# A change to a kernel

A Trainium2 kernel in raw Bass for eight cores. Each change is traced through the code before it is run; then its result is given, and at the end why.

## The inputs

The reference program's inputs, by name, type and shape, before any split over the cores:

~~~text
L0_attn_hidden_states: float32 [4, 2048, 4096]
L0_attn_Wq: float32 [4096, 4096]
L0_attn_Wk: float32 [4096, 1024]
L0_attn_Wv: float32 [4096, 1024]
L0_attn_Wo: float32 [4096, 4096]
L0_ffn_gate_qweight: int32 [4096, 1376]
L0_ffn_gate_scales: float32 [32, 11008]
L0_ffn_gate_qzeros: int32 [32, 1376]
L0_ffn_up_qweight: int32 [4096, 1376]
L0_ffn_up_scales: float32 [32, 11008]
L0_ffn_up_qzeros: int32 [32, 1376]
L0_ffn_down_qweight: int32 [11008, 512]
L0_ffn_down_scales: float32 [86, 4096]
L0_ffn_down_qzeros: int32 [86, 512]
~~~

## The kernel

This version passes the check below. Parts that the changes do not touch are left out, as marked.

~~~python
import numpy as np
from contextlib import ExitStack
import concourse.bass as bass
import concourse.mybir as mybir
from concourse.bass_utils import run_bass_kernel_spmd
F32 = mybir.dt.float32
BF16 = mybir.dt.bfloat16
I32 = mybir.dt.int32
I16 = mybir.dt.int16
ALU = mybir.AluOpType
AF = mybir.ActivationFunctionType
AX = mybir.AxisListType
# ... lines 13 to 17 left out
GN = 16.0
THETA = 10000.0
EPS = 1e-5
NEG = -30000.0
SCALE = float(1.0 / np.sqrt(np.float64(D)))
GROUPS = ([("V", 0, False), ("K", 0, False), ("K", 1, False), ("V", 1, False),
# ... lines 24 to 26 left out
TILES = ([(g, t) for t0 in (0, 4) for g in (0, 1) for t in range(t0, t0 + 4)]
         + [(g, t) for g in range(2, len(GROUPS)) for t in range(8)])
NT = len(TILES)
RING = 13
TILES += [(g, t) for g in range(len(GROUPS), len(GROUPS) + 8) for t in range(8)]
K_LIST = [i for i in range(NT) if GROUPS[TILES[i][0]][0] == "K"]
V_LIST = [i for i in range(NT) if GROUPS[TILES[i][0]][0] == "V"]
Q_LIST = [i for i in range(NT) if GROUPS[TILES[i][0]][0] == "Q"]
E_LIST = [i for i in range(NT) if GROUPS[TILES[i][0]][0] != "V"]
KT_LIST = [i for i in K_LIST if GROUPS[TILES[i][0]][2] or TILES[i][1] == 7]
KN = {i: n for n, i in enumerate(K_LIST)}
VN = {i: n for n, i in enumerate(V_LIST)}
QN = {i: n for n, i in enumerate(Q_LIST)}
EN = {i: n for n, i in enumerate(E_LIST)}
KTN = {i: n for n, i in enumerate(KT_LIST)}
BN = {i: n + 1 for n, i in enumerate(i for i in range(NT) if i not in QN)}
NB = len(BN)
ST_SLOT = {i: 15 + n if n < 8 else i + 1 for n, i in enumerate(V_LIST[:16])}
NG = len(GROUPS) + 8
NLY = 11
GU = ([(f, h) for h in range(2) for f in range(2)]
      + [(f, h) for f in range(2, NF) for h in range(2)])
UO = {fh: u for u, fh in enumerate(GU)}
# ... lines 50 to 63 left out
HP = [(0, 8), (8, 16), (16, 24), (24, 32), (32, 35), (35, 40), (40, 48), (48, 51), (51, 56), (56, 64),
      (64, 72), (72, 80), (80, 86)]
def ring_use(n):
    return n // RING + (1 if n % RING >= 8 else 0)
# ... lines 68 to 73 left out
def build_program():
    nc = bass.Bass("TRN2", target_bir_lowering=False)
    es = ExitStack()
    def din(name, shape, dty):
        return nc.dram_tensor(name, shape, dty, kind="ExternalInput").ap()
    def dint(name, shape, dty):
        return nc.dram_tensor(name, shape, dty, kind="Internal").ap()
    x_pre = din("x_pre", [2, 128, 32, 512], F32)
    x_main = din("x_main", [2, 128, 32, 512], F32)
    x_res = din("x_res", [8, 8, 128, 512], F32)
    wqkv = din("wqkv", [12, 128, 32, 512], F32)
    wo_t = din("wo_t", [8, 128, 32, 512], F32)
    pk_t = din("pk_t", [NF, 128, 2, 33, 16], I32)
    ss_t = din("ss_t", [NF, 128, 2, 128], F32)
# ... lines 88 to 94 stand in the diff
    c_cos = din("c_cos", [128, 9, 64], F32)
    c_sin = din("c_sin", [128, 9, 64], F32)
    out = nc.dram_tensor("out", [M, 4096], F32, kind="ExternalOutput").ap()
    e_sp = dint("e_sp", [2, 2, 8, 512], F32)
    o_sp = dint("o_sp", [7, 2, 128, 4, 512], BF16)
# ... lines 100 to 102 left out
    BASE = 16512
    XT, RG, R2, WW = BASE, BASE + 65536, BASE + 118784, BASE + 184320
    def sb(name, shape, dty, off):
        return nc.alloc_sbuf_tensor_at(name, shape, dty, offset=off)
# ... lines 107 to 120 left out
    ring = [sb(f"ring{i}", [128, 4, 512], BF16, RG + 4096 * i) for i in range(RING)]
    ly = ([sb(f"ly{i}", [128, 512], F32, R2 + 58368 + 2048 * i) for i in range(3)]
          + [sb(f"ly{i}", [128, 512], F32, WW + 23808 + 2048 * (i - 3)) for i in range(3, 5)]
          + [sb(f"ly{i}", [128, 512], F32, RG + 40960 + 2048 * (i - 5)) for i in range(5, NLY)])
# ... lines 125 to 130 left out
    eG = sb("eG", [128, 8, 512], BF16, R2 + 25088)
# ... lines 132 to 143 left out
    ws = [sb(f"ws{i}", [128, 66, 128], BF16, R2 + 16896 * i) for i in range(3)]
    ws.append(sb("ws3", [128, 66, 128], BF16, RG))
    pk = [sb(f"pk{i}", [128, 2, 33, 16], I32, R2 + 50688 + 4224 * i) for i in range(2)]
    wd = [sb(f"wd{i}", [128, 4, 8, 128], BF16, R2 + 35840 + 8192 * i) for i in range(3)]
    wd.append(sb("wd3", [128, 4, 8, 128], BF16, WW + 6912))
# ... lines 149 to 155 stand in the diff
    el = sb("el", [128, 2, 2, 4, 8], F32, WW + 3072)
    stat = sb("stat", [128, 6, 2, 4], F32, WW + 3584)
    skTh = sb("skTh", [128, 8, 64], BF16, WW + 3840)
    vh = sb("vh", [128, 2, 512], BF16, WW + 4864)
    cos = sb("cos", [128, 9, 64], F32, WW + 6912)
    sin = sb("sin", [128, 9, 64], F32, WW + 9216)
    sqr = [sb(f"sqr{i}", [128, 512], BF16, WW + 11520 + 1024 * i) for i in range(2)]
# ... lines 163 to 168 stand in the diff
    junk2 = [sb(f"junk2{i}", [128, 512], BF16, WW + 19712 + 1024 * i) for i in range(4)]
    Y = [sb(f"Y{i}", [128, 512], F32, WW + 15616 + 2048 * i) for i in range(4)]
    ss = [sb(f"ss{i}", [128, 2, 128], F32, WW + 3840 + 1024 * i) for i in range(2)]
    hst = [sb(f"hst{i}", [128, 512], BF16, WW + 6912 + 1024 * i) for i in range(4)]
    SG = [sb(f"SG{i}", [128, 512], F32, WW + 11520 + 2048 * i) for i in range(2)]
    dss = [sb(f"dss{i}", [128, 7, 128], BF16, WW + 19712 + 1792 * i) for i in range(2)]
    X1 = ([sb(f"X1{i}", [128, 512], F32, WW + 15616 + 2048 * i) for i in range(2)]
          + [sb(f"X1{i}", [128, 512], F32, WW + 23808 + 2048 * (i - 2)) for i in range(2, 4)])
    st = sb("st", [128, 2, 8, 8], F32, WW + 27904)
    lnp = [sb(f"lnp{i}", [128, 8, 7], F32, WW + 3072 + 256 * i) for i in range(2)]
    ps = es.enter_context(nc.psum_tensor("ps", [128, 8, 512], F32))
    def bank(i):
        return ps[:, i, :]
# ... lines 182 to 189 stand in the diff
    pe_T, pe_S, pe_PB, pe_VB, pe_O = (sem(n) for n in ("pe_T", "pe_S", "pe_PB", "pe_VB", "pe_O"))
# ... lines 191 to 196 stand in the diff
    dv_dpk, dv_wd, dv_y2, dv_st2, dv_out = (sem(n) for n in ("dv_dpk", "dv_wd", "dv_y2", "dv_st2", "dv_out"))
    ac_step, ac_e, ac_l, ac_enG, ac_G = (sem(n) for n in ("ac_step", "ac_e", "ac_l", "ac_enG", "ac_G"))
    ac_se, ac_qT, ac_PTp, ac_Sb = (sem(n) for n in ("ac_se", "ac_qT", "ac_PTp", "ac_Sb"))
    ac_O, ac_sq, ac_row, ac_te, ac_sg, ac_x1, ac_sq2, ac_out = (
        sem(n) for n in ("ac_O", "ac_sq", "ac_row", "ac_te", "ac_sg", "ac_x1", "ac_sq2", "ac_out"))
    ac_st, ac_st2 = sem("ac_st"), sem("ac_st2")
    d_c, d_cb = sem("d_c"), sem("d_cb")
    d_xp = [sem(f"d_xp{i}") for i in range(8)]
    d_xq = [sem(f"d_xq{i}") for i in range(4)]
    d_xm1 = [sem(f"d_xm1{i}") for i in range(8)]
    d_ring = [sem(f"d_ring{i}") for i in range(RING)]
    d_elst, d_el = sem("d_elst"), [sem(f"d_el{i}") for i in range(4)]
    d_ost = [sem("d_ost0"), sem("d_ost1")]
    d_oT = [sem("d_oT0"), sem("d_oT1")]
    d_xr = [sem("d_xr0"), sem("d_xr1")]
    d_yst = [sem(f"d_yst{i}") for i in range(4)]
# ... lines 213 to 219 stand in the diff
    d_out0, d_out1 = sem("d_out0"), sem("d_out1")
    def hb_at(k0, k1):
        b, at = (0, 0) if k0 < 35 else ((1, 35) if k0 < 51 else (2, 51))
        return hb[b][:, k0 - at:k1 - at, :]
    def kind(i):
        return GROUPS[TILES[i][0]][0] if 0 <= i < NT else None
# ... lines 226 to 229 left out
    def tok(i):
        return TILES[i][1]
    def el_before(i):
        kv = col(i)
        if tok(i) == 0:
            return el[:, 0, kv // 4, kv % 4, 7:8]
# ... lines 236 to 248 stand in the diff
            for j in range(4 * c, 4 * c + 4):
                if i >= NT:
                    x = oT[tt // 4][:, c, tt % 4, (j % 4) * 128:(j % 4 + 1) * 128]
                else:
                    x = (xt if main(i) else xp)[tt // 4][:, j, (tt % 4) * 128:(tt % 4 + 1) * 128]
                mm = t.matmul(bank(b), x, w_[:, j % 4, :], start=(j == 0), stop=(j == 31))
            return mm
        def dense(i):
            g, tt = TILES[i]
# ... lines 258 to 266 stand in the diff
                if tt == 0:
                    n = 8 * g + c
                    t.wait_ge(d_ring[n % RING], 16 * ring_use(n))
                if i == 32:
                    t.wait_ge(d_xp[c], 32)
                elif i == 36:
                    t.wait_ge(d_xm1[c], 32)
                if i in (NT, NT + 4) and c == 0:
                    t.wait_ge(d_oT[tt // 4], 112)
                if NT <= i < NT + 8 and c == 7:
                    t.wait_ge(ac_O, 57 + tt)
                mm = dense_mm(i, c, i % 2)
                if i >= 8 * NG - 4 and c % 2 == 0:
                    row_quarter(4 * (i - 8 * NG + 4) + c // 2)
                if c == 7:
                    mm.then_inc(pe_dense, 1)
                elif tt == 7:
                    mm.then_inc(pe_w, 1)
        def key_transposes(i):
            n = KTN[i]
            src = ko if main(i) else None
            t.wait_ge(d_cb, 64)
# ... lines 289 to 291 left out
            if main(i):
                t.wait_ge(dv_ko, KN[i] + 1)
# ... lines 294 to 296 left out
            for h in range(4):
                mm = t.transpose(TBb[:, 512 + h * 128:512 + (h + 1) * 128],
                                 sqr[i % 2][:, h * 128:(h + 1) * 128], ident[:])
                if src is not None:
                    mm = t.transpose(TBb[:, h * 128:(h + 1) * 128],
                                     src[:, tok(i), h * 128:(h + 1) * 128], ident[:])
            mm.then_inc(pe_KT, 1)
        def state_sum(i):
            n, tt = VN[i], tok(i)
            t.wait_ge(dv_ko, n + 1)
            t.wait_ge(ac_G, 4)
            t.wait_ge(dv_bank, BN[i])
# ... lines 309 to 311 left out
            for h in range(4):
                mm = t.matmul(ps[:, 6, h * 128:(h + 1) * 128], ko_p[:, tt, h * 128:(h + 1) * 128],
                              v_[:, h * 128:(h + 1) * 128], start=True, stop=True)
            mm.then_inc(pe_D, 1)
        def q_transposes(i):
# ... lines 317 to 322 left out
            for h in range(4):
                mm = t.transpose(TBb[:, 512 + h * 128:512 + (h + 1) * 128],
                                 sqr[i % 2][:, h * 128:(h + 1) * 128], ident[:])
            for h in range(4):
                mm = t.transpose(TBb[:, h * 128:(h + 1) * 128],
                                 qtr[i % 2][:, h * 128:(h + 1) * 128], ident[:])
            mm.then_inc(pe_T, 1)
        def scores(i):
            n, tt = QN[i], tok(i)
            if n % 32 == 0:
                t.wait_ge(dv_halo, col(i) // 4 + 1)
                t.wait_ge(ac_G, 16 + 8 * (col(i) // 4 + 1))
# ... lines 335 to 339 left out
            for h in range(4):
                mm = t.matmul(ps[:, 3 + h // 2, (h % 2) * 192:(h % 2 + 1) * 192],
                              sqT[n % 2][:, h * 128:(h + 1) * 128],
                              skT[:, col(i) % 4, tt * 128:tt * 128 + 192], start=True, stop=True)
            mm.then_inc(pe_S, 1)
        def weights_T(i):
# ... lines 346 to 348 left out
            for h in range(4):
                mm = t.matmul(ps[:, 5, h * 128:(h + 1) * 128], Pm[n % 2][:, h, 128:256], ident[:],
                              start=False, stop=True, skip_group_check=True)
            mm.then_inc(pe_PB, 1)
            for h in range(4):
                mm = t.matmul(ps[:, 6, h * 64:(h + 1) * 64], Pm[n % 2][:, h, 0:128], ident[:, 0:64],
                              start=True, stop=True)
            if tt < 7:
                if n // 8 * 7 + tt:
                    t.wait_ge(dv_T, n // 8 * 7 + tt)
                mm = t.matmul(ps[:, 4, 384:512], ko[:, tt, kv * 128:(kv + 1) * 128],
                              vv[:, tt, kv * 128:(kv + 1) * 128], start=True, stop=True)
            mm.then_inc(pe_VB, 1)
# ... lines 362 to 372 left out
        def post(i):
            if kind(i - 4) == "Q":
                outputs(i - 4)
            if kind(i - 3) == "Q":
                weights_T(i - 3)
            if kind(i - 2) == "Q":
# ... lines 379 to 385 left out
            if kind(i - 1) == "K" and i > 12:
                gsum(i - 1)
            if kind(i - 1) == "Q":
                q_transposes(i - 1)
        def row_quarter(n):
# ... lines 391 to 397 left out
            for j in range(8):
                mm = t.transpose(tb[:, j * 128:(j + 1) * 128],
                                 xrow[r % 4][:].rearrange("t a b -> t (a b)")
                                 .rearrange("t (p j) -> t j p", j=32)[:, 8 * q + j, :], ident[:])
            mm.then_inc(pe_x1, 1)
        for c in range(8):
            t.wait_ge(d_xp[c], 16)
            t.wait_ge(d_xm1[c], 16)
            for i in range(8):
                if i == 4:
                    t.wait_ge(d_ring[(8 + c) % RING], 16)
                mm = dense_mm(i, c, i)
                if c == 7:
                    mm.then_inc(pe_dense, 1)
        for c in range(8):
            if c % 2 == 0:
                t.wait_ge(d_xq[c // 2], 16)
            for i in range(8, 12):
                if c == 0:
                    t.wait_ge(dv_bank, BN[i - 8])
                mm = dense_mm(i, c, i - 8)
# ... lines 419 to 431 stand in the diff
            b = 2 * ((u + 1) % 4)
            t.wait_ge(dv_ws, f + 1)
            if u < 3:
                t.wait_ge(dv_te, (8, 15, 16)[u])
                t.wait_ge(ac_te, (8, 15, 16)[u])
            elif u == 3:
                t.wait_ge(dv_bank, NB + 64)
            for mat in range(2):
# ... lines 440 to 444 left out
                for kt in range(32):
                    if u == 0 and kt % 4 == 2:
                        row_quarter(16 + 8 * mat + kt // 4)
                    mm = t.matmul(bank(b + mat), ws[f % 4][:, mat * 33 + kt, :], x1T[half][:, kt, :],
                                  start=(kt == 0), stop=(kt == 31))
                mm.then_inc(pe_gu, 1)
        def down_mm(G, tt, c, kt):
            return t.matmul(bank(down_bank(G, tt)), hb_at(kt, kt + 1)[:, 0, tt * 128:(tt + 1) * 128],
                            wd[(11 * G + c) % 4][:, :, kt - CH[c][0], :], start=(kt == 0), stop=(kt == NF - 1))
        for G in range(16):
            for c, (k0, k1) in enumerate(CH):
                q = 11 * G + c
                if G == 15 and c >= 8:
                    continue
                t.wait_ge(d_wd[q % 4], 16 * (q // 4 + 1))
                for kt in range(k0, k1):
# ... lines 461 to 467 stand in the diff
                        elif kt == 0:
                            t.wait_ge(dv_y2, 4 * (G - 2) + tt + 1)
                        mm = down_mm(G, tt, c, kt)
                        if kt == NF - 1:
                            mm.then_inc(pe_dn, 1)
                        elif kt == k1 - 1 and tt == 3:
                            mm.then_inc(pe_wd, 1)
        for tt in range(4):
            for c in range(8, 11):
# ... lines 477 to 479 left out
                for kt in range(*CH[c]):
                    mm = down_mm(15, tt, c, kt)
            mm.then_inc(pe_dn, 1)
    def dve_program(v):
        step = Count()
        def heads(b):
            return bank(b).rearrange("p (h d) -> p h d", h=4)
        def stat_of(what, i):
            return stat[:, what, i % 2, :]
        def negmax(i):
            v.wait_ge(pe_dense, i + 1)
            return v.tensor_reduce(out=stat_of(0, i), in_=heads(bank_of(i)), axis=AX.X, op=ALU.max, negate=True)
        def rope_products(i):
            Ab, Bb = (A_m, B_m) if main(i) else (A_p, B_p)
            tt = tok(i) if main(i) else 8
            src = heads(bank_of(i))
# ... lines 496 to 502 stand in the diff
                                   op0=ALU.mult, op1=ALU.mult)
            return v.tensor_tensor(out=dst[:, :, 64:128], in0=src[:, :, 0:64], in1=sn, op=ALU.mult)
        def rope_sum(i):
            Ab, Bb = (A_m, B_m) if main(i) else (A_p, B_p)
            return v.tensor_tensor(out=sqr[i % 2][:], in0=Ab[:], in1=Bb[:], op=ALU.add)
        def k_front(i):
            if i not in KTN:
                negmax(i).then_inc(dv_nm, 1)
                return
            negmax(i)
            if KTN[i]:
                v.wait_ge(dv_sk, KTN[i])
            rope_products(i).then_inc(dv_nm, 1)
        def k_gate(i):
            if i in KTN:
                n = KTN[i]
                if n >= 2:
                    v.wait_ge(pe_KT, n - 1)
                v.wait_ge(dv_nm, EN[i] + 1)
                rope_sum(i).then_inc(dv_sk, 1)
# ... lines 523 to 528 stand in the diff
            v.reciprocal(out=stat_of(2, i), in_=stat_of(1, i)).then_inc(dv_step, 1)
            step.next()
            v.wait_ge(ac_enG, n + 1)
            v.wait_ge(dv_step, step.n)
            dst = ko if main(i) else ko_p
            if 8 <= n < 16:
                v.wait_ge(pe_D, n - 7)
            for h in range(4):
                s = slice(h * 128, (h + 1) * 128)
                ins = v.scalar_tensor_tensor(out=dst[:, tok(i), s], in0=ek[i % 2][:, s],
                                             scalar=stat[:, 2, i % 2, h:h + 1], in1=ga[i % 2][:, s],
                                             op0=ALU.mult, op1=ALU.mult)
            ins.then_inc(dv_ko, 1)
        def k_evac(i):
# ... lines 543 to 546 left out
            if main(i):
                v.tensor_copy(out=koT[:, :, tok(i) * 128:(tok(i) + 1) * 128], in_=dec)
                v.tensor_copy(out=skT[:, :, 64 + tok(i) * 128:64 + (tok(i) + 1) * 128],
# ... lines 550 to 558 left out
        def v_evac(i):
            n, tt = VN[i], tok(i)
            v.wait_ge(pe_dense, i + 1)
            if main(i):
                if n == 24:
                    v.wait_ge(pe_O, 32)
                dst = vv[:, tt, :]
            elif tt == 7:
                dst = vh[:, n // 8, :]
            else:
                if n >= 8:
                    v.wait_ge(pe_D, n - 1)
                dst = vr[n if n < 8 else n % 2][:]
            v.tensor_scalar(out=dst, in0=bank(bank_of(i)), scalar1=0.5, scalar2=0.0,
                            op0=ALU.mult, op1=ALU.add).then_inc(dv_bank, 1)
        def pre_state(i):
# ... lines 575 to 581 left out
            for h in range(4):
                ins = v.scalar_tensor_tensor(out=Ts[:, kc * 4 + h, :], in0=Ts[:, kc * 4 + h, :],
# ... lines 584 to 586 left out
            ins.then_inc(dv_Tp, 1)
        def s_mask(i):
# ... lines 589 to 593 left out
            for b in range(2):
                ins = v.scalar_tensor_tensor(
                    out=sws[:, 2 * b:2 * b + 2, :].rearrange("p h c -> p (h c)"),
                    in0=ps[:, 3 + b, 0:384], scalar=SCALE, in1=mk[:], op0=ALU.mult, op1=ALU.add)
            ins.then_inc(dv_step, 1)
# ... lines 599 to 603 left out
        def s_norm(i):
# ... lines 605 to 608 left out
            for h in range(4):
                ins = v.tensor_scalar(out=Pm[n % 2][:, h, 64:256], in0=Pm[n % 2][:, h, 64:256],
                                      scalar1=stat[:, 5, i % 2, h:h + 1], scalar2=0.0,
                                      op0=ALU.mult, op1=ALU.add)
            ins.then_inc(dv_P, 1)
# ... lines 614 to 621 left out
        def q_sum(i):
            n = QN[i]
            if n >= 2:
                v.wait_ge(pe_T, n - 1)
            v.wait_ge(dv_nm, EN[i] + 1)
            rope_sum(i).then_inc(dv_sq, 1)
        def q_norm(i):
            n = QN[i]
            kv = col(i) % 4
            v.wait_ge(ac_e, EN[i] + 1)
            v.reciprocal(out=stat_of(2, i), in_=stat_of(1, i)).then_inc(dv_step, 1)
            v.wait_ge(dv_step, step.next())
            v.wait_ge(ac_G, 16 + 8 * (col(i) // 4 + 1))
            for h in range(4):
                s = slice(h * 128, (h + 1) * 128)
                ins = v.scalar_tensor_tensor(out=qtr[i % 2][:, s], in0=ek[i % 2][:, s],
                                             scalar=stat[:, 2, i % 2, h:h + 1],
                                             in1=eG[:, tok(i), kv * 128:(kv + 1) * 128],
                                             op0=ALU.mult, op1=ALU.mult)
            ins.then_inc(dv_q, 1)
        def state(i):
# ... lines 643 to 646 left out
            if tok(i):
                v.wait_ge(dv_T, n // 8 * 7 + tok(i))
# ... lines 649 to 652 left out
        def q_slot(i):
            at = None
            if kind(i - 2) == "Q":
                at = s_mask(i - 2)
            if kind(i) == "Q":
# ... lines 658 to 660 left out
            if kind(i) == "Q":
                if QN[i]:
                    v.wait_ge(dv_sq, QN[i])
                rope_products(i).then_inc(dv_nm, 1)
            if kind(i - 3) == "Q":
# ... lines 666 to 668 left out
            if kind(i) == "Q":
                q_sum(i)
                q_norm(i)
            if kind(i - 3) == "Q" and tok(i - 3) < 7:
                state(i - 3)
        v_evac(0)
        v_evac(1)
        v_evac(2)
# ... lines 677 to 691 stand in the diff
        for i in range(12, NT):
            if kind(i) == "V":
                v_evac(i)
            if kind(i) == "K":
                k_front(i)
            q_slot(i)
            if kind(i - 1) == "K" and i > 12:
# ... lines 699 to 704 stand in the diff
                if ST_SLOT[k] == i:
                    pre_state(k)
            if i == 34:
                v.wait_ge(d_cb, 64)
                halo(0)
                for b in range(2):
                    ins = v.memset(Pm[b][:, :, 0:64], 0.0)
            if i == 84:
                halo(1)
        def dq(f, p):
            b, z = f % 4, f % 2
            w16 = ws[b][:].bitcast(I16)
            if p < 4:
# ... lines 718 to 725 left out
                ins = v.tensor_scalar(out=w16[:, :, p * 32:(p + 1) * 32],
# ... lines 727 to 729 left out
                if p == 3:
                    ins.then_inc(dv_pk, 1)
            elif p < 6:
                m = p - 4
                v.wait_ge(dv_pk, f + 1)
                v.tensor_tensor(out=w16[:, m * 33:m * 33 + 32, :], in0=w16[:, m * 33:m * 33 + 32, :],
                                in1=w16[:, m * 33 + 32, :].unsqueeze(1).broadcast_to([128, 32, 128]),
                                op=ALU.subtract).then_inc(dv_step, 1)
                step.next()
            else:
# ... lines 740 to 743 left out
                ins = v.tensor_tensor(out=ws[b][:, j0:j0 + 16, :], in0=w16[:, j0:j0 + 16, :],
                                      in1=ss[z][:, m, :].unsqueeze(1).broadcast_to([128, 16, 128]),
                                      op=ALU.mult)
                if p == 9:
                    ins.then_inc(dv_ws, 1)
# ... lines 749 to 758 left out
        def row_pieces(r):
# ... lines 760 to 762 left out
            for g in (0, 2, 4, 5, 6):
                n = 7 * r + g
                v.wait_ge(d_ly[n % NLY], 16 * (n // NLY + 1))
                ins = v.tensor_scalar(out=xrow[r % 4][:, 4 * g:4 * g + 4, :].rearrange("p a b -> p (a b)"),
                                      in0=ly[n % NLY][:], scalar1=lnp[0][:, r, 2:3],
                                      scalar2=lnp[0][:, r, 4:5], op0=ALU.add, op1=ALU.mult)
            ins.then_inc(dv_row, 1)
# ... lines 770 to 775 left out
        for b in range(2):
            ins = v.memset(lnp[b][:, :, 6:7], EPS)
        ins.then_inc(dv_eps, 1)
        for w in range(64):
            i = NT + w
            if w < 4:
                q_slot(i)
            v.wait_ge(pe_dense, i + 1)
            v.wait_ge(d_xr[w % 2], 16 * (w // 2 + 1))
            if w >= 4:
                v.wait_ge(d_yst[w % 4], 16 * (w // 4))
# ... lines 787 to 793 stand in the diff
                v.wait_ge(ac_O, 64)
                v.wait_ge(d_ost[0], 16 * 28)
                v.wait_ge(d_ost[1], 16 * 28)
            if 8 <= w < 28:
# ... lines 798 to 805 left out
        def h_mult(u):
# ... lines 807 to 810 left out
            v.tensor_tensor(out=hst[u % 4][:], in0=bank(2 * ((u + 1) % 4) + 1), in1=SG[u % 2][:],
                            op=ALU.mult).then_inc(dv_h, 1)
        def dq_down(k):
# ... lines 814 to 821 left out
            for p in range(4):
                ins = v.tensor_scalar(out=w16[:, :, p * 32:(p + 1) * 32], in0=dpk[b][:].bitcast(I16),
                                      scalar1=4 * p, scalar2=15,
                                      op0=ALU.logical_shift_right, op1=ALU.bitwise_and)
            ins.then_inc(dv_dpk, 1)
            v.wait_ge(dv_dpk, k + 1)
            for s, (k0, k1) in enumerate(SEG):
                ins = v.tensor_tensor(out=w16[:, k0:k1, :], in0=w16[:, k0:k1, :],
                                      in1=w16[:, 86 + s, :].unsqueeze(1).broadcast_to([128, k1 - k0, 128]),
                                      op=ALU.subtract)
            ins.then_inc(dv_step, 1)
            v.wait_ge(dv_step, step.next())
            v.wait_ge(d_dss[b], 16 * (k // 2 + 1))
            for s, (k0, k1) in enumerate(SEG):
                ins = v.tensor_tensor(out=wst[:, k0:k1, :], in0=w16[:, k0:k1, :],
                                      in1=dss[b][:, s, :].unsqueeze(1).broadcast_to([128, k1 - k0, 128]),
                                      op=ALU.mult)
            ins.then_inc(dv_wd, 1)
# ... lines 840 to 861 left out
        for z in range(64):
            G, tt = z // 4, z % 4
# ... lines 864 to 867 left out
            v.tensor_tensor(out=yrow[tt][:, 512 * (G % 8):512 * (G % 8) + 512], in0=bank(down_bank(G, tt)),
                            in1=X1[tt][:], op=ALU.add).then_inc(dv_y2, 1)
            if G == 15:
                row_var(1, 4 + tt, dv_st2, ac_sq2)
                out_rows(4 + tt)
            elif z == 31:
                for r in range(4):
                    row_var(1, r, dv_st2, ac_sq2)
# ... lines 876 to 892 stand in the diff
            a.wait_ge(ac_step, step.next())
# ... lines 894 to 911 stand in the diff
            if n < 56:
                if n >= 2:
                    a.wait_ge(d_ost[n % 2], 16 * (n // 2))
                dst = ost[n % 2][:]
            else:
                if tt >= 4:
                    a.wait_ge(pe_dense, NT)
                dst = oT[tt // 4][:, 7, tt % 4, :]
            a.activation(out=dst, in_=bank(7), func=AF.Copy).then_inc(ac_O, 1)
        def q_evac(i):
            n = QN[i]
            a.wait_ge(pe_T, n + 1)
            if n >= 2:
                a.wait_ge(pe_S, n - 1)
            a.activation(out=sqT[n % 2][:], in_=TBb[:, 512:1024], func=AF.Copy)
            if n >= 3:
                a.wait_ge(pe_O, n - 2)
            a.activation(out=qT[n % 3][:], in_=TBb[:, 0:512], func=AF.Copy).then_inc(ac_qT, 1)
        def s_exps(i):
# ... lines 931 to 934 left out
            for h in range(4):
                ins = a.activation(out=Pm[n % 2][:, h, 64:256], in_=sws[:, h, :], func=AF.Exp,
                                   bias=stat[:, 3, i % 2, h:h + 1], scale=1.0,
                                   accum_out=stat[:, 4, i % 2, h:h + 1])
            ins.then_inc(ac_se, 1)
        def prev_evac(i):
# ... lines 941 to 944 left out
            a.activation(out=PTp[n % 2][:], in_=ps[:, 6, 0:256].rearrange("p (h q) -> p h q", h=4),
                         func=AF.Copy).then_inc(ac_PTp, 1)
        def state_bf(i):
# ... lines 948 to 953 left out
            if tok(i):
                a.wait_ge(dv_T, n // 8 * 7 + tok(i))
            a.activation(out=Sb[n % 2][:], in_=Ts[:, kv, :], func=AF.Identity,
                         scale=el_before(i)).then_inc(ac_Sb, 1)
        def q_slot(i):
            if kind(i - 4) == "Q":
                o_evac(i - 4)
            if kind(i - 1) == "Q":
                q_evac(i - 1)
            if kind(i - 2) == "Q":
                s_exps(i - 2)
            if kind(i) == "Q":
                exps(i)
            if kind(i - 3) == "Q":
# ... lines 968 to 987 stand in the diff
            a.activation(out=junk[k % 2][:], in_=src, func=AF.Identity, scale=1.0 / HID,
                         accum_out=st[:, 0, r, g:g + 1])
            a.activation(out=junk[2 + k % 2][:], in_=src, func=AF.Square, scale=1.0 / 64,
                         accum_out=st[:, 1, r, g:g + 1]).then_inc(done, 1)
        def row_std(p, r, var, done):
            z = lnp[p]
            a.wait_ge(var, r + 1)
            a.activation(out=z[:, r, 4:5], in_=z[:, r, 3:4], func=AF.Ln, bias=z[:, r, 6:7],
                         scale=1.0).then_inc(ac_step, 1)
            a.wait_ge(ac_step, step.next())
            a.activation(out=z[:, r, 4:5], in_=z[:, r, 4:5], func=AF.Exp, scale=-0.5).then_inc(ac_step, 1)
            a.wait_ge(ac_step, step.next())
            a.activation(out=z[:, r, 5:6], in_=z[:, r, 2:3], func=AF.Identity,
                         scale=z[:, r, 4:5]).then_inc(done, 1)
        def row_pieces(r):
# ... lines 1003 to 1005 left out
            for g in (1, 3, 7):
                n = 7 * r + g
                if g < 7:
                    a.wait_ge(d_ly[n % NLY], 16 * (n // NLY + 1))
                ins = a.activation(out=xrow[r % 4][:, 4 * g:4 * g + 4, :].rearrange("p a b -> p (a b)"),
                                   in_=Y[r % 4][:] if g == 7 else ly[n % NLY][:], func=AF.Identity,
                                   scale=lnp[0][:, r, 4:5], bias=lnp[0][:, r, 5:6])
            ins.then_inc(ac_row, 1)
        def row_evac(r):
            for q in (1, 3):
                a.wait_ge(pe_x1, 4 * r + q + 1)
                a.activation(out=x1T[r // 4][:, 8 * q:8 * q + 8, r % 4 * 128:(r % 4 + 1) * 128],
                             in_=ps[:, 4 + q, :].bitcast(BF16).rearrange("p (j t) -> p j t", j=8),
                             func=AF.Copy).then_inc(ac_te, 1)
        for w in range(64):
            if w < 4:
                q_slot(NT + w)
            a.wait_ge(dv_bank, NB + w + 1)
            sums(Y[w % 4][:], junk, w, w % 8, w // 8, ac_sq)
# ... lines 1025 to 1033 left out
        for u in range(len(GU)):
# ... lines 1035 to 1037 left out
            a.activation(out=SG[u % 2][:], in_=bank(2 * ((u + 1) % 4)), func=AF.Silu).then_inc(ac_sg, 1)
        def residual(z):
            G, tt = z // 4, z % 4
            r = 4 * (G // 8) + tt
            a.wait_ge(d_x1[tt], 16 * (G + 1))
            a.activation(out=X1[tt][:], in_=X1[tt][:], func=AF.Identity,
                         scale=lnp[0][:, r, 4:5], bias=lnp[0][:, r, 5:6]).then_inc(ac_x1, 1)
        def out_rows(r):
            row_std(1, r, dv_st2, ac_st2)
            a.wait_ge(ac_st2, r + 1)
            for j in range(2, 4):
                y_ = yrow[r % 4][:, 1024 * j:1024 * j + 1024]
                a.activation(out=y_, in_=y_, func=AF.Identity, scale=lnp[1][:, r, 4:5],
# ... lines 1051 to 1053 left out
        for z in range(64):
            G, tt = z // 4, z % 4
            a.wait_ge(dv_y2, z + 1)
            sums(yrow[tt][:, 512 * (G % 8):512 * (G % 8) + 512], junk2, z, 4 * (G // 8) + tt, G % 8, ac_sq2)
            if G < 15:
                residual(z + 4)
            if G == 15:
                out_rows(4 + tt)
            elif z == 31:
                for r in range(4):
                    out_rows(r)
    def pool_program(g):
        def w_chunk(n):
            c = n % 8
            if n >= 8 + RING:
                g.wait_ge(pe_w if (n - RING) % 8 < 7 else pe_dense, w_freed(n - RING))
            g.dma_start(out=ring[n % RING][:] if n >= 8 else first_w[c][:],
                        in_=(wqkv[SLAB_OF[n // 8]] if n < NT else wo_t[n // 8 - 16])[:, 4 * c:4 * c + 4, :]
                        ).then_inc(d_ring[n % RING] if n >= 8 else d_xm1[c], 16)
        def w_freed(n):
            return (n // 8 - 1) * 7 + n % 8 + 1 if n % 8 < 7 else n // 8 * 8 + 8
        def m_chunk(half, c):
            g.dma_start(out=xt[half][:, 4 * c:4 * c + 4, :],
                        in_=x_main[half][:, 4 * c:4 * c + 4, :]).then_inc(d_xm1[c] if half else d_xp[c], 16)
        for c in range(8):
            g.dma_start(out=xp[0][:, 4 * c:4 * c + 4, :],
# ... lines 1080 to 1090 stand in the diff
                g.wait_ge(pe_dense, 12)
                for c in range(4):
                    m_chunk(0, c)
            elif n == 25:
                for c in range(4, 8):
                    m_chunk(0, c)
            elif n == 34:
# ... lines 1098 to 1100 left out
            elif n == 44:
                g.wait_ge(dv_Tp, 16)
                g.wait_ge(ac_G, 16)
# ... lines 1104 to 1117 left out
        for z in range(64):
            G, tt = z // 4, z % 4
            if G:
                g.wait_ge(dv_y2, z - 3)
            g.dma_start(out=X1[tt][:], in_=y_sp[4 * (G // 8) + tt][:, 512 * (G % 8):512 * (G % 8) + 512]
# ... lines 1123 to 1129 left out
                            g.wait_ge(ac_out, 2 * r + j - 1)
                        g.dma_start(out=out[128 * r:128 * r + 128, 1024 * j:1024 * j + 1024],
                                    in_=yrow[r][:, 1024 * j:1024 * j + 1024]).then_inc(d_out0, 16)
    def sp_program(y):
        def xr_load(w):
# ... lines 1135 to 1141 stand in the diff
                k = i - 1
                n = KN[k]
                row = el_m if main(k) else el_p
                y.wait_ge(ac_G, n + 1)
                y.dma_start(out=e_sp[n // 16][n // 8 % 2][tok(k):tok(k) + 1, :],
# ... lines 1147 to 1150 left out
                with nc.allow_non_contiguous_dma(reason="a column of decays for each head"):
                    y.dma_start(out=el[:, n // 16, n // 8 % 2, :, tok(k):tok(k) + 1],
                                in_=e_sp[n // 16][n // 8 % 2][tok(k):tok(k) + 1, :]
                                .rearrange("t (h d) -> d h t", h=4)).then_inc(d_el[n // 8], 16)
            if kind(i - 4) == "Q":
# ... lines 1156 to 1160 left out
            if i in (124, 128):
# ... lines 1162 to 1166 left out
                y.wait_ge(pe_dense, i)
# ... lines 1168 to 1178 left out
        def ly_load(n):
            r, g = n // 7, n % 7
            if n >= NLY:
                m = n - NLY
# ... lines 1183 to 1185 left out
            y.dma_start(out=ly[n % NLY][:], in_=y_sp[r][:, 512 * g:512 * g + 512]).then_inc(d_ly[n % NLY], 16)
        for w in range(64):
            y.wait_ge(dv_bank, NB + w + 1)
            y.dma_start(out=y_sp[w % 8][:, 512 * (w // 8):512 * (w // 8) + 512],
                        in_=Y[w % 4][:]).then_inc(d_yst[w % 4], 16)
# ... lines 1191 to 1201 left out
            elif w == 55:
                y.wait_ge(pe_dense, 8 * NG - 8)
# ... lines 1204 to 1221 left out
        def hb_load(half, n):
            k0, k1 = HP[n]
            y.dma_start(out=hb_at(k0, k1), in_=h_sp[half][:, k0:k1, :]).then_inc(d_hb[n], 16)
# ... lines 1225 to 1306 left out
def _weights(inputs):
# ... lines 1308 to 1312 left out
    wqkv = np.stack([c.reshape(32, 128, 512).transpose(1, 0, 2) for c in cols])
    p = np.arange(128)
    j = np.arange(32)
    il = 128 * (p[None, :] // 4) + 8 * (j[:, None] // 2) + 2 * (p[None, :] % 4) + j[:, None] % 2
    n = np.arange(128)
# ... lines 1318 to 1320 left out
    feat = (np.arange(32)[:, None] * 128 + hid[None, :]).reshape(-1)
    wo_t = np.ascontiguousarray(wo[:, feat].reshape(32, 128, 8, 512).transpose(2, 1, 0, 3))
    words = np.array([[word_of(w, kt) for w in range(16)] for kt in range(NF)])
    ffn = 8 * words[:, e // 2] + in_tile[None, :]
    pk_t = np.empty((NF, 128, 2, 33, 16), np.int32)
    ss_t = np.empty((NF, 128, 2, 128), np.float32)
    for m, nm in enumerate(("gate", "up")):
# ... lines 1328 to 1337 left out
    dpk_t = np.empty((32, 128, 93, 16), np.int32)
    dss_t = np.empty((32, 128, 7, 128), np.float32)
    dqr = dq[ffn.T.reshape(-1)].reshape(128, NF, 32, 16)
    dpk_t[:, :, 0:NF, :] = dqr.transpose(2, 0, 1, 3)
    for s, (k0, _) in enumerate(SEG):
# ... lines 1343 to 1345 left out
    ident = np.eye(128, dtype=np.float32)
    tri = np.triu(np.ones((128, 128), np.float32))
    qi = np.arange(128)[:, None]
    pos = np.arange(192)[None, :] - 64
    ok = (pos <= qi) & (pos >= qi - 64)
    mN = np.where(ok, 0.0, NEG).astype(np.float32)
    mF = np.where(ok & (pos >= 0), 0.0, NEG).astype(np.float32)
# ... lines 1353 to 1359 stand in the diff
def kernel(**inputs):
    if "nc" not in _NC:
        _NC["nc"] = build_program()
    x = np.asarray(inputs["L0_attn_hidden_states"])
    shared, feat, first, trig = _weights(inputs)
    maps = []
    for core in range(8):
        b, hf = core // 2, core % 2
        xm = x[b, hf * M:(hf + 1) * M]
        xp = x[b, 0:M] if hf else np.zeros((M, HID), np.float32)
        def halves(a):
            return np.ascontiguousarray(a.reshape(2, 512, 32, 128).transpose(0, 3, 2, 1))
        def table(t):
            rows = t[hf * M:(hf + 1) * M].reshape(8, 128, 64)
            rows = np.concatenate([rows, t[None, M - 128:M]], axis=0)
            return np.ascontiguousarray(rows.transpose(1, 0, 2))
        d = dict(shared)
        d.update(x_main=halves(xm), x_pre=halves(xp),
                 x_res=np.ascontiguousarray(xm[:, feat].reshape(8, 128, 8, 512).transpose(2, 0, 1, 3)),
                 c_maskF=shared["c_maskN"] if hf else first,
                 c_cos=table(trig[0]), c_sin=table(trig[1]))
        maps.append(d)
    res = run_bass_kernel_spmd(_NC["nc"], maps, core_ids=list(range(8)))
    out = np.empty((B, N, HID), np.float32)
    for core in range(8):
# ... lines 1385 to 1387 left out
~~~

## The check

Each version is built for the chip and then run in the instruction-level simulator with its race detector on. The run must end, and the outputs must be finite and agree with the reference within bounds. A version can fail by a data race, a semaphore race, a deadlock, NaN or inf, wrong values, a read of memory that it has not written, or a refusal by the build. The simulator fills memory that was never written with NaN and refuses most reads of bytes that still belong to an earlier tile.

## Change 1, to the kernel above

~~~diff
--- before.py
+++ after.py
@@ -88,7 +88,6 @@
     dpk_t = din("dpk_t", [32, 128, 93, 16], I32)
     dss_t = din("dss_t", [32, 128, 7, 128], F32)
     c_ident = din("c_ident", [128, 128], F32)
-    c_U = din("c_U", [128, 128], F32)
     c_cmask = din("c_cmask", [128, 128], F32)
     c_maskN = din("c_maskN", [128, 384], F32)
     c_maskF = din("c_maskF", [128, 384], F32)
@@ -149,7 +148,6 @@
     wst = sb("wst", [128, 93, 128], BF16, RG + 17408)
     dpk = [sb("dpk0", [128, 93, 16], I32, R2 + 59136), sb("dpk1", [128, 93, 16], I32, RG + 41216)]
     ident = sb("ident", [128, 128], BF16, WW)
-    Uc = sb("Uc", [128, 128], F32, WW + 256)
     cmask = sb("cmask", [128, 128], BF16, WW + 768)
     maskN = sb("maskN", [128, 384], BF16, WW + 1024)
     maskF = sb("maskF", [128, 384], BF16, WW + 1792)
@@ -163,6 +161,8 @@
     qtr = [sb(f"qtr{i}", [128, 512], BF16, WW + 13568 + 1024 * i) for i in range(2)]
     ek = [sb(f"ek{i}", [128, 512], F32, WW + 15616 + 2048 * i) for i in range(2)]
     ga = [sb(f"ga{i}", [128, 512], F32, WW + 19712 + 2048 * i) for i in range(2)]
+    g_hi, g_mid = qtr
+    g_lo = [sb(f"g_lo{i}", [128, 512], BF16, WW + 19712 + 2048 * i) for i in range(2)]
     Ts = sb("Ts", [128, 8, 128], F32, WW + 23808)
     xr = [sb(f"xr{i}", [128, 512], F32, WW + 6912 + 2048 * i) for i in range(2)]
     junk = [sb(f"junk{i}", [128, 512], BF16, WW + 11520 + 1024 * i) for i in range(4)]
@@ -182,8 +182,12 @@
     TBb = ps[:, 2, :].bitcast(BF16)
     def down_bank(G, tt):
         return (4 * (G % 2) + 2 + tt) % 8
+    def in_block(i):
+        return NT + 8 <= i < 8 * NG - 8
     def bank_of(i):
-        return i if i < 8 else (i - 8 if i < 12 else i % 2)
+        if i < 12:
+            return i % 8
+        return 4 * (i // 4 % 2) + i % 4 if in_block(i) else i % 2
     def sem(name):
         return es.enter_context(nc.semaphore(name))
     pe_dense, pe_w, pe_G, pe_KT, pe_D = (sem(n) for n in ("pe_dense", "pe_w", "pe_G", "pe_KT", "pe_D"))
@@ -191,6 +195,7 @@
     pe_x1, pe_gu, pe_dn, pe_wd = (sem(n) for n in ("pe_x1", "pe_gu", "pe_dn", "pe_wd"))
     dv_step, dv_bank, dv_nm, dv_ko, dv_sk = (sem(n) for n in ("dv_step", "dv_bank", "dv_nm", "dv_ko", "dv_sk"))
     dv_skT, dv_halo, dv_Tp, dv_T, dv_snm = (sem(n) for n in ("dv_skT", "dv_halo", "dv_Tp", "dv_T", "dv_snm"))
+    ac_hi, ac_mid, dv_rest, dv_lo = (sem(n) for n in ("ac_hi", "ac_mid", "dv_rest", "dv_lo"))
     dv_sq, dv_q, dv_PT, dv_P = (sem(n) for n in ("dv_sq", "dv_q", "dv_PT", "dv_P"))
     dv_eps, dv_st, dv_row, dv_te = sem("dv_eps"), sem("dv_st"), sem("dv_row"), sem("dv_te")
     dv_pk, dv_ws, dv_h = (sem(n) for n in ("dv_pk", "dv_ws", "dv_h"))
@@ -213,7 +218,8 @@
     d_ly = [sem(f"d_ly{i}") for i in range(NLY)]
     d_pk, d_ss = [sem("d_pk0"), sem("d_pk1")], [sem("d_ss0"), sem("d_ss1")]
     d_hst = [sem(f"d_hst{i}") for i in range(4)]
-    d_hb = [sem(f"d_hb{i}") for i in range(len(HP))]
+    d_hb = d_ly + [sem(f"d_hb{i}") for i in range(NLY, len(HP))]
+    HB0 = [16 * len(range(n, 56, NLY)) if n < NLY else 0 for n in range(len(HP))]
     d_dpk, d_dss = [sem("d_dpk0"), sem("d_dpk1")], [sem("d_dss0"), sem("d_dss1")]
     d_x1 = [sem(f"d_x1{i}") for i in range(4)]
     d_wst, d_wd = sem("d_wst"), [sem(f"d_wd{i}") for i in range(4)]
@@ -236,13 +242,19 @@
         return el[:, 1, kv // 4, kv % 4, tok(i) - 1:tok(i)]
     def pe_program(t):
         def gsum(i):
-            t.wait_ge(dv_bank, BN[i])
+            t.wait_ge(dv_lo, KN[i] + 1)
+            if i < 8:
+                t.wait_ge(ac_e, EN[i] + 1)
+            if i == K_LIST[0]:
+                t.wait_ge(d_cb, 64)
             if i >= 8:
                 t.wait_ge(ac_G, KN[i])
                 nq = sum(1 for q in Q_LIST if q < i)
                 if nq:
                     t.wait_ge(dv_snm, nq)
-            t.matmul(bank(i if i < 8 else 3), Uc[:], ga[i % 2][:], start=True, stop=True).then_inc(pe_G, 1)
+            for n, part in enumerate((g_hi, g_mid, g_lo[i % 2])):
+                mm = t.matmul(bank(i if i < 8 else 3), cmask[:], part[:], start=(n == 0), stop=(n == 2))
+            mm.then_inc(pe_G, 1)
         def dense_mm(i, c, b):
             g, tt = TILES[i]
             w_ = ring[(8 * g + c) % RING] if g else first_w[c]
@@ -258,9 +270,12 @@
             if i < 14:
                 t.wait_ge(dv_bank, BN[i - 4])
             elif i >= NT + 2:
-                t.wait_ge(dv_bank, NB + i - NT - 1)
+                t.wait_ge(dv_bank, NB + i - NT - (1 if i >= 8 * NG - 6 or i < NT + 8 else 7))
             elif kind(i - 2) == "Q":
                 t.wait_ge(ac_e, EN[i - 2] + 1)
+            elif kind(i - 2) == "K":
+                t.wait_ge(ac_e, EN[i - 2] + 1)
+                t.wait_ge(dv_bank, BN[i - 2])
             else:
                 t.wait_ge(dv_bank, BN[i - 2])
             for c in range(8):
@@ -419,13 +434,31 @@
                 if c == 7:
                     mm.then_inc(pe_dense, 1)
             if c % 2 == 1:
-                t.wait_ge(d_c, 48)
-                gsum(4 + c // 2)
+                    gsum(4 + c // 2)
         for i in range(12, NT):
             dense(i)
             post(i)
+        def wo_block(i0):
+            for i in range(i0, i0 + 4):
+                if i >= NT + 16:
+                    t.wait_ge(dv_bank, NB + i - NT - 7)
+                elif i % 4 < 2 and i < NT + 12:
+                    t.wait_ge(dv_bank, NB + 7 + i % 4)
+            for c in range(8):
+                if i0 % 8 == 0:
+                    n = i0 + c
+                    t.wait_ge(d_ring[n % RING], 16 * ring_use(n))
+                for i in range(i0, i0 + 4):
+                    mm = dense_mm(i, c, bank_of(i))
+                    if c == 7:
+                        mm.then_inc(pe_dense, 1)
+                    elif i % 8 == 7:
+                        mm.then_inc(pe_w, 1)
         for i in range(NT, 8 * NG):
-            dense(i)
+            if not in_block(i):
+                dense(i)
+            elif i % 4 == 0:
+                wo_block(i)
             if i < NT + 4:
                 post(i)
         for u, (f, half) in enumerate(GU):
@@ -461,7 +494,7 @@
                     if G % 8 == 0:
                         for n, piece in enumerate(HP):
                             if piece[0] == kt:
-                                t.wait_ge(d_hb[n], 16 * (G // 8 + 1))
+                                t.wait_ge(d_hb[n], HB0[n] + 16 * (G // 8 + 1))
                     for tt in range(4):
                         if kt == 0 and G < 2:
                             t.wait_ge(dv_h, 169 + 2 * G + tt // 2)
@@ -496,7 +529,7 @@
             cs = cos[:, tt, :].unsqueeze(1).broadcast_to([128, 8, 64])
             sn = sin[:, tt, :].unsqueeze(1).broadcast_to([128, 4, 64])
             dst = Bb[:].rearrange("p (h d) -> p h d", h=4)
-            v.wait_ge(d_c, 48)
+            v.wait_ge(d_c, 32)
             v.tensor_tensor(out=Ab[:].rearrange("p (e d) -> p e d", e=8),
                             in0=bank(bank_of(i)).rearrange("p (e d) -> p e d", e=8), in1=cs, op=ALU.mult)
             v.scalar_tensor_tensor(out=dst[:, :, 0:64], in0=src[:, :, 64:128], scalar=-1.0, in1=sn,
@@ -523,6 +556,13 @@
             v.wait_ge(ac_l, KN[i] + 1)
             v.scalar_tensor_tensor(out=ga[i % 2][:], in0=bank(bank_of(i)), scalar=0.0, in1=ga[i % 2][:],
                                    op0=ALU.min, op1=ALU.subtract).then_inc(dv_bank, 1)
+        def k_rest(i):
+            v.wait_ge(ac_hi, KN[i] + 1)
+            v.tensor_tensor(out=ga[i % 2][:], in0=ga[i % 2][:], in1=g_hi[:], op=ALU.subtract).then_inc(dv_rest, 1)
+        def k_lo(i):
+            v.wait_ge(ac_mid, KN[i] + 1)
+            v.wait_ge(dv_rest, KN[i] + 1)
+            v.tensor_tensor(out=g_lo[i % 2][:], in0=ga[i % 2][:], in1=g_mid[:], op=ALU.subtract).then_inc(dv_lo, 1)
         def k_norm(i):
             n = KN[i]
             v.wait_ge(ac_e, EN[i] + 1)
@@ -677,15 +717,14 @@
         k_front(4)
         v_evac(3)
         k_gate(4)
-        k_front(5)
-        k_gate(5)
-        k_norm(4)
-        k_front(6)
-        k_gate(6)
-        k_norm(5)
-        k_front(7)
-        k_gate(7)
-        k_norm(6)
+        k_rest(4)
+        for i in range(5, 8):
+            k_front(i)
+            k_lo(i - 1)
+            k_gate(i)
+            k_rest(i)
+            k_norm(i - 1)
+        k_lo(7)
         for i in range(8, 12):
             v_evac(i)
         k_norm(7)
@@ -699,6 +738,8 @@
                 k_norm(i - 1)
             if kind(i) == "K":
                 k_gate(i)
+                k_rest(i)
+                k_lo(i)
             if i - 2 in KTN:
                 k_evac(i - 2)
             for k in V_LIST[:16]:
@@ -787,7 +828,7 @@
                 v.wait_ge(ac_sq, w - 3)
             if w >= 60:
                 v.wait_ge(ac_row, w - 59)
-            v.tensor_tensor(out=Y[w % 4][:], in0=bank(i % 2), in1=xr[w % 2][:],
+            v.tensor_tensor(out=Y[w % 4][:], in0=bank(bank_of(i)), in1=xr[w % 2][:],
                             op=ALU.add).then_inc(dv_bank, 1)
             if w == 5:
                 v.wait_ge(pe_O, 64)
@@ -876,17 +917,18 @@
                     out_rows(r)
     def act_program(a):
         step = Count()
-        def exps(i):
+        def exps(i, h0=0, h1=4):
             a.wait_ge(dv_nm, EN[i] + 1)
-            for h in range(4):
+            for h in range(h0, h1):
                 s = slice(h * 128, (h + 1) * 128)
                 ins = a.activation(out=ek[i % 2][:, s], in_=ps[:, bank_of(i), s], func=AF.Exp,
                                    bias=stat[:, 0, i % 2, h:h + 1], scale=1.0,
                                    accum_out=stat[:, 1, i % 2, h:h + 1])
-            ins.then_inc(ac_e, 1)
-        def k_front(i):
-            exps(i)
+            if h1 == 4:
+                ins.then_inc(ac_e, 1)
+        def k_log(i):
             g = ga[i % 2]
+            a.wait_ge(dv_nm, EN[i] + 1)
             if KN[i] >= 2:
                 a.wait_ge(dv_ko, KN[i] - 1)
             a.activation(out=g[:], in_=bank(bank_of(i)), func=AF.Abs).then_inc(ac_step, 1)
@@ -894,18 +936,28 @@
             a.activation(out=g[:], in_=g[:], func=AF.Exp, scale=-1.0).then_inc(ac_step, 1)
             a.wait_ge(ac_step, step.next())
             a.activation(out=g[:], in_=g[:], func=AF.Ln, bias=1.0).then_inc(ac_l, 1)
+        def k_hi(i):
+            a.wait_ge(dv_bank, BN[i])
+            if KN[i]:
+                a.wait_ge(pe_G, KN[i])
+            if KN[i] == 24:
+                a.wait_ge(pe_T, 32)
+            a.activation(out=g_hi[:], in_=ga[i % 2][:], func=AF.Copy).then_inc(ac_hi, 1)
+        def k_mid(i):
+            a.wait_ge(dv_rest, KN[i] + 1)
+            a.activation(out=g_mid[:], in_=ga[i % 2][:], func=AF.Copy).then_inc(ac_mid, 1)
         def k_decay(i):
             n = KN[i]
             G = bank(i if i < 8 else 3)
             a.wait_ge(pe_G, n + 1)
-            a.activation(out=ga[i % 2][:], in_=G, func=AF.Exp, scale=-1.0).then_inc(ac_enG, 1)
+            a.activation(out=ga[i % 2][:], in_=G, func=AF.Exp, scale=-1.0 / GN).then_inc(ac_enG, 1)
             if main(i):
-                a.activation(out=eG[:, tok(i), :], in_=G, func=AF.Exp)
+                a.activation(out=eG[:, tok(i), :], in_=G, func=AF.Exp, scale=1.0 / GN)
             row = el_m if main(i) else el_p
             if n:
                 a.wait_ge(d_elst, 16 * n)
             a.activation(out=row[96:128, :], in_=ps[96:128, i if i < 8 else 3, :],
-                         func=AF.Exp).then_inc(ac_G, 1)
+                         func=AF.Exp, scale=1.0 / GN).then_inc(ac_G, 1)
         def o_evac(i):
             n, tt = QN[i], tok(i)
             a.wait_ge(pe_O, n + 1)
@@ -968,20 +1020,26 @@
                 prev_evac(i - 3)
             if kind(i - 2) == "Q":
                 state_bf(i - 2)
-        k_front(4)
-        k_front(5)
-        k_decay(4)
-        k_front(6)
-        k_decay(5)
-        k_front(7)
-        k_decay(6)
+        for i in range(4, 8):
+            k_log(i)
+            k_hi(i)
+            exps(i, 0, 2)
+            if i > 4:
+                k_decay(i - 1)
+            k_mid(i)
+            exps(i, 2, 4)
         k_decay(7)
         for i in range(12, NT):
             if kind(i - 1) == "K" and i > 12:
                 k_decay(i - 1)
             if kind(i) == "K":
-                k_front(i)
+                k_log(i)
             q_slot(i)
+            if kind(i) == "K":
+                k_hi(i)
+                exps(i, 0, 2)
+                k_mid(i)
+                exps(i, 2, 4)
         def sums(src, junk, k, r, g, done):
             if k >= 2:
                 a.wait_ge(done, k - 1)
@@ -1080,11 +1138,12 @@
                         in_=x_pre[0][:, 4 * c:4 * c + 4, :]).then_inc(d_xp[c], 16)
             w_chunk(c)
             w_chunk(8 + c)
+            if c == 1:
+                for dst, src in ((ident, c_ident), (cmask, c_cmask), (maskN, c_maskN), (maskF, c_maskF)):
+                    g.dma_start(out=dst[:], in_=src).then_inc(d_cb, 16)
         for c in range(4):
             g.dma_start(out=xp[1][:, 8 * c:8 * c + 8, :],
                         in_=x_pre[1][:, 8 * c:8 * c + 8, :]).then_inc(d_xq[c], 16)
-        for dst, src in ((ident, c_ident), (cmask, c_cmask), (maskN, c_maskN), (maskF, c_maskF)):
-            g.dma_start(out=dst[:], in_=src).then_inc(d_cb, 16)
         for n in range(16, 8 * NG):
             w_chunk(n)
             if n == 20:
@@ -1135,7 +1194,7 @@
             if w >= 2:
                 y.wait_ge(dv_bank, NB + w - 1)
             y.dma_start(out=xr[w % 2][:], in_=x_res[w // 8][w % 8]).then_inc(d_xr[w % 2], 16)
-        for dst, src in ((Uc, c_U), (cos, c_cos), (sin, c_sin)):
+        for dst, src in ((cos, c_cos), (sin, c_sin)):
             y.dma_start(out=dst[:], in_=src).then_inc(d_c, 16)
         for i in range(NT + 4):
             if kind(i - 1) == "K":
@@ -1353,7 +1412,7 @@
     inv = 1.0 / THETA ** (2.0 * np.arange(64, dtype=np.float64) / D)
     fr = np.arange(N, dtype=np.float64)[:, None] * inv[None, :]
     shared = dict(wqkv=wqkv, wo_t=wo_t, pk_t=pk_t, ss_t=ss_t, dpk_t=dpk_t, dss_t=dss_t,
-                  c_ident=ident, c_U=(tri / GN).astype(np.float32), c_cmask=tri,
+                  c_ident=ident, c_cmask=tri,
                   c_maskN=np.tile(mN, (1, 2)))
     trig = [np.cos(fr).astype(np.float32), np.sin(fr).astype(np.float32)]
     return shared, feat, np.tile(mF, (1, 2)), trig
~~~

### Trace

**Step 1. Hunks in order.**
- `c_U` and `Uc` go; `cmask` (bf16) takes their place in `gsum`.
- `g_hi, g_mid = qtr`; `g_lo[i]` lies at WW+19712+2048*i, the first 1024 bytes of `ga[i]`.
- `bank_of` gives tiles 136..183 banks 0..7 in blocks of four.
- New semaphores `ac_hi, ac_mid, dv_rest, dv_lo`. `d_hb` reuses the eleven `d_ly`, with offsets `HB0`.
- `gsum` becomes three accumulating matmuls with new waits. `dense` waits change for K and for i ≥ NT+2.
- `wo_block` is added; the `d_c` count drops from 48 to 32.
- DVE gains `k_rest` and `k_lo`; the prologue is reordered. `Y` reads `bank_of(i)`.
- ACT's `k_front` splits into `k_log`, `k_hi`, `k_mid` and two halves of `exps`; `k_decay` scales by 1/GN.
- Pool loads the constants at c == 1; SP sends two tables.

**Step 2. Arithmetic and operands.** Before, U = tri/GN times g. Now tri times (hi+mid+lo), with `scale=-1.0 / GN`, `scale=1.0 / GN` and the row `Exp` also scaled, so all three printed readers of G agree. Tri is 0/1, exact in bf16, and three bf16 parts hold about 24 bits. The parts form one group, `start=(n == 0)`, within one bank (512 fp32). Both operands are bf16 in SBUF, which is legal.

**Step 3. Does `k_lo` destroy its own input?** It reads fp32 `ga` and writes bf16 `g_lo` at the same base. Element j is written at bytes 2j..2j+1 and read at 4j..4j+3, so no write reaches an unread element in an ascending stream. The Trainium skill's VectorE page gives `tensor_tensor` no two-port mode, which is the mode that breaks overlaps. Safe.

**Step 4. The chain for one K tile.** `k_gate` writes ga and increments `dv_bank`. `k_hi` waits `a.wait_ge(dv_bank, BN[i])`. `k_rest` overwrites ga after `ac_hi`. `k_mid` waits `dv_rest`. `k_lo` waits both `ac_mid` and `dv_rest`, so its same-engine read after `k_rest` also has a semaphore. `gsum` waits `dv_lo`. `k_decay` overwrites ga, `g_lo` included, only after `pe_G`. For reuse of `g_hi` and `g_mid`, `k_hi` waits `pe_G >= KN[i]`, meaning the previous K's matmuls are done, and these followed that tile's `k_rest` and `k_lo`. Closed on every edge.

**Step 5. Prologue by hand, tiles 4..7: deadlock or early overwrite?**
- Tile 4: DVE runs `k_front(4)`, `v_evac(3)`, `k_gate(4)`, `k_rest(4)`; ACT runs log, hi, half of exps, mid, the other half. `dv_bank` counts 0,1,2,3,4 in BN order.
- Tile 5: DVE `k_front(5)`, then `k_lo(4)` gives dv_lo = 1. PE `gsum(4)` at c=1 needs dv_lo 1, ac_e 1 and d_cb 64. ACT `k_hi(5)` needs dv_bank for 5, whose `k_gate(5)` follows `k_lo(4)`, and pe_G 1. `k_decay(4)` then lets `k_norm(4)` finish.
- Tile 6: `k_front(6)` rewrites stat slot 0. `k_norm(4)` waited ac_e 1 before it, so all four heads of tile 4 had been read. `k_log(6)` waits dv_ko 1.
- Tile 7 repeats this; `k_lo(7)` precedes `v_evac(8..11)`, and `gsum(7)` follows dense 8..11 on PE.

`gsum` overwrites the logits in bank i for i < 8, and `if i < 8: t.wait_ge(ac_e, ...)` covers the late exps. No cycle.

**Step 6. PSUM neighbours.** `exps` now comes after `k_hi`, which waited for DVE's bank read, so ACT and DVE do not meet in one bank. `dense(14)` overwrites bank 0 of K tile 12: it waits both `ac_e` and `dv_bank`. `gsum(12)` uses bank 3, last evacuated from tile 11. dv_lo for 12 hangs on `dv_bank` BN[12], a count that includes tile 11.

**Step 7. qtr shared with Q tiles.** The waits at n = 24 place 32 Q tiles ahead of K number 24; `if KN[i] == 24: a.wait_ge(pe_T, 32)` clears their reads. In the other direction, `q_norm` waits `ac_G` at 24 or 32, which follows every `gsum` of that phase. Does the wait block? The last transposes come in the post of the next tile. ACT's `q_slot` runs before `k_hi` and its `q_evac` already needs that count, so no new dependence arises. The buffers of lines 107 to 120 are left out; an alias of WW+13568 there cannot be judged.

**Step 8. At the Q to K seam, can DVE stall in `k_lo` while ACT is still in `q_slot`?** DVE's `q_slot(i)` comes before `k_gate(i)`, so the printed work that ACT and PE need from that slot is already issued. ACT reaches `k_hi` and `k_mid`. `gsum`'s `dv_snm` wait is met in DVE's `q_slot` of the following iteration, after its scores on PE. The order of `post` in lines 379 to 385 is left out.

**Step 9. wo blocks.** NT = 128 and 8*NG = 192, from 16 + 8 groups.
- Block 136: banks 0..3. Tiles 136 and 137 wait NB+7 and NB+8, the evacuations of 134 (bank 0) and 135 (bank 1).
- Block 140: banks 4..7, no wait of its own. Bank 7's last reader, `o_evac(127)`, is covered by `ac_O` 57+7 = 64 in `dense(135)`. Bank 4's state read sits in DVE's slot for 129, before NB+7.
- Block 144: tile 144 waits NB+9, w=8, tile 136, the same bank. The last block, 180, waits NB+45..48 for 172..175.
- Tail: `dense(184)` waits NB+49, tile 176, bank 0; 185 waits NB+50; 186 waits NB+57, tile 184. `row_quarter` at 188 uses banks 4..7 after NB+59, which includes 180..183.

`pe_dense` rises in tile order. `pe_w` rises in the second block of each group (i % 8 == 7), after the last use of a chunk. Eight chunks fit a ring of 13, so the group's second pass finds them resident.

**Step 10. Shared d_ly and d_hb.** 56 ly loads: slot 0 gets n = 0,11,..,55, six (96); slots 1..10 get five (80). `HB0` gives the same. Wait values 96+16 and 80+16 then follow, plus 16 for the second half. Piece 0 needs h of f = 0..7, while u = 2 already requires dv_te and ac_te 16, so all ly waits have passed. Lines 1225 to 1306 are left out.

**Step 11. Removed waits.** `d_c` now receives two loads, 32, and `rope_products` waits 32. PE's wait went with Uc; cmask's first read has `d_cb` 64 at tile 4, four loads. Pool's early loads have no wait ahead that could block them.

**Step 12. Weighing.** No printed line breaks. The riskiest new accesses are `g_hi`/`g_mid` in qtr, closed by `pe_G >= KN[i]`, `pe_T >= 32` and `ac_G`, and banks 4..7 of block 140, closed by `ac_O` 64 and NB+7. What remains is an unseen alias of qtr or an unseen wait on `d_c` or `d_hb`. The forecast is a pass.

Verdict before the run: it passes the check (chance of passing: 82 in 100).

### Result

The version passed the check.

## Why change 1 passed

A near version failed with a data race:

~~~text
PsumBankConflict: PSUM bank conflict (core 0): PE WRITE(ps) and the earlier Activation READ(ps) both use PSUM bank 4, partitions 0-31, and nothing orders them: the earlier instruction is Activation instruction #9 and engine PE is only synchronized with Activation instructions through #7.
Prior Instruction I-33948 : ACT Activation out=[dt.float32@ek0_156_set+384:[[512, 128], [1, 128]], dt.float32@stat_147_set+11:[[48, 128], [1, 1]]] in=[dt.float32@ps_set+2432:[[4096, 128], [1, 128]], dt.float32@stat_147_set+3:[[48, 128], [1, 1]], 1, 0] func=ActivationFunctionType.Exp  update:S[ac_e]++1
[cut]
~~~

From that version to this one:

~~~diff
--- before.py
+++ after.py
@@ -244,4 +244,6 @@
         def gsum(i):
             t.wait_ge(dv_lo, KN[i] + 1)
+            if i < 8:
+                t.wait_ge(ac_e, EN[i] + 1)
             if i == K_LIST[0]:
                 t.wait_ge(d_cb, 64)
@@ -1033,9 +1035,10 @@
             if kind(i) == "K":
                 k_log(i)
+            q_slot(i)
+            if kind(i) == "K":
                 k_hi(i)
                 exps(i, 0, 2)
                 k_mid(i)
                 exps(i, 2, 4)
-            q_slot(i)
         def sums(src, junk, k, r, g, done):
             if k >= 2:
~~~

In tiles 4 to 7 the logits sit in bank i, and `gsum` writes its sum into that same bank: `bank(i if i < 8 else 3)`. Before the change, ACT ran all four `exps` ahead of the `Abs`, `Exp` and `Ln` chain. `ac_l`, then `dv_bank`, therefore came after those reads. The change moves `exps(i, 2, 4)` behind `k_mid`, while `dv_lo` hangs only on `ac_mid` and `dv_rest`. A wait on `dv_lo` alone leaves heads 2 and 3 unordered with the first matmul.

The near version shows this. ACT's order for tile 4 is `Abs`, `Exp`, `Ln`, `k_hi`, two heads, `k_mid`, two heads: `k_mid` is the seventh and head 3 the ninth. The message says PE is synchronized through #7 and the open read is #9. Its `ps_set+2432` is 4*512+384, head 3 of bank 4, and it updates `ac_e`. The printed part of the message does not name the PE instruction, but PE's next write to bank 4 after dense tile 4 is `gsum(4)`, whose `dv_lo` wait reaches ACT's `k_mid`, #7, and no further.

`if i < 8: t.wait_ge(ac_e, EN[i] + 1)` closes it: for tile 4 it asks for 1, given only by head 3. The diff's other hunk moves `q_slot(i)` in ACT's loop from tile 12 on, so it does not bear on tile 4. From tile 12 the sum goes to bank 3, and `dense` waits `ac_e` before reusing the logits' bank. The rule is the message's, and the Trainium skill's page on PSUM states it too: two engines must not use one bank and quadrant at once.

The trace in hindsight. The forecast was right. Step 5 decided it: it saw that `gsum` overwrites the logits for i < 8 and that the `ac_e` wait "covers the late exps", which is exactly the pair in the near version's message. Steps 7, 8 and 10 touched left-out lines (other aliases of the `qtr` bytes, part of `post`, the callers of `hb_load`). The pass settles those doubts for the simulator's check and settles nothing about the chip.

To carry over. When some reads of a PSUM bank are moved behind the increment that used to come after them, check that the next writer of that bank waits on the last moved read, here `ac_e`, and not only on the chain that feeds its operands.
